# A change to a kernel

A Trainium2 kernel in raw Bass. Each change is traced through the code before it is run; then its result is given, and at the end why.

## The inputs

From the reference program:

~~~python
kernel_name = 'mk_adj_ffn_d1_adj_r2_f91e2a'
~~~

The reference program's inputs, by name, type and shape:

~~~text
x: float32 [64, 128, 384]
adj: float32 [64, 128, 128]
L0_gnn_Wq: float32 [384, 384]
L0_gnn_Wk: float32 [384, 384]
L0_gnn_Wv: float32 [384, 384]
L0_gnn_bv: float32 [384]
L0_gnn_Wo: float32 [384, 384]
L0_gnn_bo: float32 [384]
L0_ffn_router_w: float32 [4, 384]
L0_ffn_router_b: float32 [4]
L0_ffn_w1: float32 [4, 384, 768]
L0_ffn_b1: float32 [4, 768]
L0_ffn_w2: float32 [4, 768, 384]
L0_ffn_b2: float32 [4, 384]
L0_ffn_ln_g: float32 [384]
L0_ffn_ln_b: float32 [384]
~~~

## The kernel

This version passes the check below. Parts that the changes do not touch are left out, as marked.

~~~python
import math
from contextlib import ExitStack
import concourse.bass as bass
from concourse import mybir
F32 = mybir.dt.float32
F32R = mybir.dt.float32r
I32 = mybir.dt.int32
ALU = mybir.AluOpType
ACT = mybir.ActivationFunctionType
AX = mybir.AxisListType
P = 128
BANK = 512
# ... lines 13 to 18 left out
def reached(engine, semaphore, count):
    if not isinstance(count, int) or count > 0:
        engine.wait_ge(semaphore, count)
def gnn_moe_kernel(nc, x, adj, Wq, Wk, Wv, bv, Wo, bo, router_w, router_b, w1, b1, w2, b2, ln_g, ln_b, out):
    B, N, D = x.shape
    E, _, F = w1.shape
    HEAD = 32
    HEADS = D // HEAD
    DC = D // P
    FC = F // P
    QUAD = P // HEAD
# ... lines 30 to 32 left out
    PTC = HEADS * N // BANK
    HPB = BANK // N
    HALF = F // 2
# ... lines 36 to 39 left out
    FOLDED = N >> FOLDS
# ... lines 41 to 45 left out
    with ExitStack() as ctx:
        def sb(name, shape, dt=F32, to=ctx):
            return to.enter_context(nc.sbuf_tensor(name, shape, dt))
        def ps(name, shape, dt=F32):
            return ctx.enter_context(nc.psum_tensor(name, shape, dt))
        def sem(name):
            return ctx.enter_context(nc.semaphore(name))
        ident = sb("ident", [P, P])
# ... lines 54 to 66 left out
        s1 = ExitStack()
# ... lines 68 to 72 left out
        for m in range(2):
            wt_hi.append(sb(f"wt_hi{m}", [P, DC, D], F32R, s1))
            wt_lo.append(sb(f"wt_lo{m}", [P, DC, D], F32R, s1))
# ... lines 76 to 79 left out
        v_sb = [[sb(f"v_sb{p}{g}", [P, D], F32, s1) for g in range(2)] for p in range(2)]
# ... lines 81 to 85 left out
        wt_hi.append(sb("wt_hi2", [P, DC, D], F32R, s1))
        wt_lo.append(sb("wt_lo2", [P, DC, D], F32R, s1))
        xt_hi.append(sb("xt_hi1", [P, DC, 2 * N], F32R, s1))
        xt_lo.append(sb("xt_lo1", [P, DC, 2 * N], F32R, s1))
        adj_in = [sb(f"adj_in{p}", [P, 2, N], F32, s1) for p in range(2)]
        q_t.append(sb("q_t1", [P, DC, 2 * N], F32, s1))
        k_t.append(sb("k_t1", [P, DC, 2 * N], F32, s1))
# ... lines 93 to 95 left out
        att, prob = [], []
        for g in range(2):
            att.append(sb(f"att{g}", [P, HEADS, N], F32, s1))
            if g == 1:
# ... lines 100 to 110 stand in the diff
        wt_hi.append(sb("wt_hi3", [P, DC, D], F32R, s1))
# ... lines 112 to 117 stand in the diff
        sb("gap", [P, 640], F32, s1)
        rw_t = sb("rw_t", [P, DC, E], F32, s1)
# ... lines 120 to 128 left out
        part = sb("part", [P, HEADS, FOLDED + 1], F32, s1)
        heads = sb("heads", [P, 8, HEADS], F32, s1)
        neg_max, row_sum = [heads[:, g] for g in range(2)], [heads[:, 2 + g] for g in range(2)]
        folded, pad, guarded, inverse_sum = (heads[:, i] for i in range(4, 8))
# ... lines 133 to 148 left out
        xz.append(sb("xz1", [P, 2, D]))
        b2_wide = sb("b2_wide", [P, E, D])
        half_t = sb("half_t", [P, 2, HALF])
        xz.append(sb("xz2", [P, 2, D]))
        lng_wide = sb("lng_wide", [P, D])
        lnb_wide = sb("lnb_wide", [P, D])
        xz.append(sb("xz3", [P, 2, D]))
        under = {}
# ... lines 157 to 163 stand in the diff
        assert edge == 2 * E * FC * D
        bank = [ps(f"bank{i}", [P, BANK]) for i in range(8)]
# ... lines 166 to 176 left out
        xt_mm, xt_hi_done, xt_lo_done = sem("xt_mm"), sem("xt_hi_done"), sem("xt_lo_done")
        qk_mm, qk_done = sem("qk_mm"), sem("qk_done")
# ... lines 179 to 188 stand in the diff
        ut_mm, ut_taken, pooled_done = sem("ut_mm"), sem("ut_taken"), sem("pooled_done")
        ut_rounded, ut_split = sem("ut_rounded"), sem("ut_split")
        weighed_done, logit_mm, logits_taken, route_step, gap_done, tanh_gap, routed = sem("weighed_done"), sem("logit_mm"), sem("logits_taken"), sem("route_step"), sem("gap_done"), sem("tanh_gap"), sem("routed")
# ... lines 192 to 212 left out
        def has(n):
            return 0 <= n < B
# ... lines 215 to 224 left out
        def qk_count(h):
            return 2 * (min(h, B - 3) + 3)
# ... lines 227 to 253 left out
        def flat(v):
            return v.rearrange("p c n -> p (c n)")
# ... lines 256 to 266 left out
        def _(sp):
# ... lines 268 to 311 left out
            for h in STEPS:
# ... lines 313 to 330 left out
                if h == B - 1:
                    sp.wait_ge(o_mm, B - 2)
# ... lines 333 to 353 left out
            sp.wait_ge(wo_mm, B)
# ... lines 355 to 365 left out
            def load_rest():
                sp.wait_ge(logit_mm, 2)
# ... lines 368 to 388 left out
        def _(pe):
            def split_product(acc, lhs, rhs, start=True, stop=True):
                terms = [(a, b, c) for c in range(len(lhs)) for a, b in ((0, 0), (0, 1), (1, 0))]
                for n, (a, b, c) in enumerate(terms):
                    last = nc.tensor.matmul(acc, lhs[c][a], rhs[c][b], start=start and n == 0,
                                            stop=stop and n == len(terms) - 1)
                return last
            def transpose_weights(m):
                pe.wait_ge(w_loaded[m], 16)
                for dc in range(DC):
# ... lines 399 to 401 left out
                    for oc in range(DC):
                        last = nc.tensor.transpose(bank[n % 4][:, oc * P:(oc + 1) * P],
                                                   w_raw[m][:, oc, dc * P:(dc + 1) * P], ident[:])
                    last.then_inc(wt_mm, 1)
            def scores(n):
                p, cols = slot(n), slice((n % 2) * N, (n % 2 + 1) * N)
                reached(pe, qk_done, qk_count(2 * pair(n) - 1))
                reached(pe, max_done, QUAD * n)
                reached(pe, pt_act, 2 * (n - 1))
                reached(pe, pt_vec, n - 1)
                reached(pe, pooled_done, n - 3)
                for c in range(DC):
                    for r in range(QUAD):
                        rows = slice(HEAD * r, HEAD * (r + 1))
                        last = nc.tensor.matmul(bank[r][:, c * N:(c + 1) * N], q_t[p][rows, c, cols], k_t[p][rows, c, cols],
                                                start=True, stop=True)
                last.then_inc(s_mm, 1)
            def project_qk(h):
                m, t = h % 2, pair(h + 2)
                if h < 0:
# ... lines 422 to 430 stand in the diff
                    if oc > 0:
                        last.then_inc(qk_mm, 1)
            def project_v(n):
# ... lines 434 to 436 left out
                if n == B - 8:
                    pe.wait_ge(logits_taken, 1)
                reached(pe, xt_lo_done, n + 1)
                reached(pe, v_done, n)
                split_product(bank[7][:, 0:D], [(xt_hi[p][:, c, cols], xt_lo[p][:, c, cols]) for c in range(DC)],
                              [(wt_hi[2][:, c, :], wt_lo[2][:, c, :]) for c in range(DC)]).then_inc(v_mm, 1)
            def project_o(n):
                reached(pe, ot_lo_done, n + 1)
                reached(pe, xt_lo_done, min(n + 7, B))
                reached(pe, x1_done, n)
                g = n % 2
# ... lines 448 to 454 stand in the diff
                else:
                    reached(pe, pt_vec, n)
# ... lines 457 to 480 stand in the diff
                reached(pe, u_done, n + 1)
                reached(pe, max_done, QUAD * min(n + 4, B))
                reached(pe, pooled_done, n)
                for c in range(DC):
                    last = nc.tensor.transpose(bank[3][:, c * N:(c + 1) * N], xu[third(n)][:, n % 2, 1, c * P:(c + 1) * P], ident[:])
                last.then_inc(ut_mm, 1)
            def transpose_x(n):
# ... lines 488 to 490 left out
                for c in range(DC):
                    last = nc.tensor.transpose(bank[6][:, c * N:(c + 1) * N], xn[n % 2][:, c * P:(c + 1) * P], ident[:])
                last.then_inc(xt_mm, 1)
            def logits(half):
                pe.wait_ge(weighed_done, (half + 1) * DC)
                pe.wait_ge(const_ready, 1)
                reached(pe, logits_taken, half)
                for c in range(DC):
                    last = nc.tensor.matmul(logit_ps[half], ones[:], weighed[:, c].rearrange("p e b -> p (e b)"),
                                            start=c == 0, stop=c == DC - 1)
                last.then_inc(logit_mm, 1)
# ... lines 502 to 506 left out
            def first_layer(b, k, m, lap, e):
                i = b * K + k
                reached(pe, ut_split, b + 1)
                for s in range(2):
# ... lines 511 to 513 left out
                    last = split_product(hid_ps[k][s][:, 0:HALF], [(ut_in[m % 2][:, 0, c, :], ut_in[m % 2][:, 1, c, :]) for c in range(DC)],
                                         [tuple(w[:].rearrange("p e c f -> p (e c f)")[:, bass.ds(e * (DC * F) + (c * F + s * HALF), HALF)]
                                                for w in (w1_hi, w1_lo)) for c in range(DC)])
                last.then_inc(h_mm, 1)
            pe.wait_ge(ident_ready, 2)
            transpose_weights(0)
            for h in STEPS:
                if h == 0:
                    pe.wait_ge(wt_lo_done, 4 * DC)
                if has(h):
# ... lines 524 to 536 left out
                    transpose_u(B - 2)
                if h == B:
# ... lines 539 to 545 stand in the diff
                        project_o(h - 2)
                    if has(h - 1):
                        transpose_probs(h - 1, 0)
                        transpose_probs(h - 1, 1)
                    if has(h - 3):
# ... lines 551 to 557 stand in the diff
                        logits(0)
                    if has(h - 1):
                        attend(h - 1)
                    if has(h + 5):
# ... lines 562 to 567 left out
            def transpose_act(b, k):
# ... lines 569 to 573 left out
                    reached(pe, at_lo_done, 2 * i)
                for c in range(FC):
# ... lines 576 to 582 stand in the diff
                                               hid[k][:, c // DC, (c % DC) * P:(c % DC + 1) * P], ident[:])
                last.then_inc(at_mm, 1)
            def second_layer(b, k, m, e):
                i = b * K + k
# ... lines 587 to 594 stand in the diff
                    last = split_product(y_ps[m % 2][:, 0:D], [(hi[:, c, :], lo[:, c, :]) for c in chunks],
                                         [tuple(w.rearrange("p e c d -> p (e c d)")[:, bass.ds(e * (FC * D) + c * D, D)]
                                                for w in (w2_both[:, 1], w2_both[:, 0])) for c in chunks],
                                         start=k == 0 and s == 0, stop=k == K - 1 and s == 1)
                last.then_inc(y_mm, 1)
            def expert_step(b, m, lap):
                for k in range(K):
                    ahead = isinstance(b, int) and b == 0
# ... lines 603 to 611 left out
                    if isinstance(b, int) and (b, k) == (1, 0):
                        transpose_u(B - 1)
                    if graph(b, -1):
                        if isinstance(b, int) and b == 1 and k == 0:
                            pe.wait_ge(w2_loaded, 16 * 6)
                        second_layer(b - 1, k, m - 1, second_e)
                    if isinstance(b, int) and (b, k) == (1, 0):
# ... lines 619 to 621 left out
        def _(act):
            def round_weights(m):
                for n in range(m * DC, (m + 1) * DC):
                    act.wait_ge(wt_mm, n + 1)
# ... lines 626 to 635 stand in the diff
                nc.scalar.activation(xt_hi[p][:, :, cols], bank[6][:, 0:D].rearrange("p (c n) -> p c n", c=DC), ACT.Copy).then_inc(xt_hi_done, 1)
            def exps(n, quadrants):
                g = n % 2
                for r in quadrants:
                    reached(act, max_done, QUAD * n + r + 1)
                    if r == 0:
                        reached(act, pt_mm, PTC * (n - 1))
                        reached(act, guard_done, n - 1)
# ... lines 644 to 650 stand in the diff
                reached(act, ut_mm, n - 3)
                nc.scalar.activation(xu[p][:, g, 1, :], xu[p][:, g, 0, :], ACT.Identity, bias=shift2[g][:], scale=rs2[g][:]).then_inc(u_done, 1)
            def take_qk(h):
# ... lines 654 to 656 left out
                nc.scalar.activation(to[:, 0:2, :], bank[4][:].rearrange("p (c n) -> p c n", c=2), ACT.Copy, scale=scale).then_inc(qk_done, 1)
                reached(act, qk_mm, 2 * (h + 2) + 2)
                nc.scalar.activation(to[:, 2, :], bank[5][:, 0:2 * N], ACT.Copy, scale=scale).then_inc(qk_done, 1)
            def take_probs(n, c):
                reached(act, pt_mm, PTC * n + c + 1)
                nc.scalar.activation(pt[c][:], bank[c][:], ACT.Copy).then_inc(pt_act, 1)
            def take_u(n):
                g = n % 2
# ... lines 665 to 674 stand in the diff
                reached(act, xt_mm, n - 1)
                nc.scalar.activation(xn[g][:], x_in[slot(n)][:, g, :], ACT.Identity, bias=shift1[g][:], scale=rs1[g][:]).then_inc(xn_done, 1)
            def round_piece(j):
# ... lines 678 to 683 left out
                nc.scalar.activation(rounded, raw_piece.bitcast(F32), ACT.Copy).then_inc(piece_hi, 1)
            def load_w1_hi(e):
                act.dma_start(w1_hi[:, e].bitcast(F32), w1h_dram[e]).then_inc(w1h_loaded, 16)
            def load_w2(first, last):
                cols = slice(under[first][0], under[last][1])
# ... lines 689 to 716 left out
            def load_under_scores():
                act.wait_ge(s_mm, B)
                act.wait_ge(max_done, QUAD * B)
                act.wait_ge(exp_done, HEADS * (B - 1))
                act.wait_ge(fold_done, FOLDS * (B - 1))
                act.wait_ge(pt_mm, PTC * (B - 1))
                load_w2("adj", "prob0")
            def load_under_exps():
                act.wait_ge(exp_done, HEADS * B)
                act.wait_ge(fold_done, FOLDS * B)
                load_w2("att1", "fold")
            def load_under_probs():
# ... lines 729 to 735 stand in the diff
                reached(act, ut_loaded[m % 2], 16 * (2 * lap + m // 2 + 1))
                nc.scalar.activation(flat(ut_in[m % 2][:, 0]), flat(ut_in[m % 2][:, 1]).bitcast(F32), ACT.Copy).then_inc(ut_rounded, 1)
# ... lines 738 to 740 left out
            def choice(b, k):
                i = b * K + k
                cell = expert[0:1].rearrange("p b k -> p (b k)")
                cell = cell[:, i:i + 1] if isinstance(i, int) else cell[:, bass.ds(i, 1)]
# ... lines 745 to 769 left out
            for h in range(STEPS.start, B - 1):
# ... lines 771 to 774 left out
                if has(h + 4):
# ... lines 776 to 782 left out
                if has(h):
                    exps(h, (0, 1))
                if has(h - 3):
# ... lines 786 to 789 left out
                if has(h - 1):
                    take_probs(h - 1, 0)
# ... lines 792 to 799 stand in the diff
                    round_weights(0)
# ... lines 801 to 804 left out
                if has(h):
# ... lines 806 to 813 stand in the diff
            take_u(B - 4)
            load_under_exps()
# ... lines 816 to 822 stand in the diff
            normalise_x1(B - 2)
            take_u(B - 3)
            act.wait_ge(routed, 1)
            act.wait_ge(wo_mm, B)
# ... lines 827 to 829 left out
            def split_act_hi(b, k, m):
# ... lines 831 to 835 left out
                for s in range(2):
                    nc.scalar.activation(flat(hi[:, s * DC:(s + 1) * DC, :]), banks[s][:, 0:HALF],
                                         ACT.Copy, scale=gate_col[:, col, 1:2]).then_inc(at_hi_done, 1)
            def invert(b, k, e):
                i = b * K + k
                with act.If(e == MISH):
# ... lines 842 to 844 left out
                    if isinstance(b, int) and b == 0:
# ... lines 846 to 851 left out
            def expert_step(b, m, lap):
                for k in range(K):
# ... lines 854 to 861 left out
                    if isinstance(b, int) and (b, k) == (0, 1):
                        take_u(B - 1)
                    if isinstance(b, int) and (b, k) == (3, 0):
# ... lines 865 to 867 left out
                    if k == 0 and graph(b, 1) and not (isinstance(b, int) and b < 1):
# ... lines 869 to 871 left out
        def _(pool):
            nc.gpsimd.memset(ident[:], 0.0).then_inc(ident_ready, 1)
# ... lines 874 to 879 left out
            for e in range(E):
                nc.gpsimd.memset(e_wide[:, e:e + 1], float(e))
                last = nc.gpsimd.memset(e_less[:, e:e + 1], float(e - E))
            last.then_inc(const_ready, 1)
            pool.wait_ge(ident_ready, 1)
# ... lines 885 to 895 stand in the diff
                reached(pool, xn_done, n - 1)
# ... lines 897 to 900 left out
                nc.gpsimd.tensor_scalar(shift1[g][:], mv1[g][:, 0:1], rs1[g][:], -1.0, ALU.mult, ALU.mult).then_inc(rs1_ready, 1)
            def root2(n):
                g = n % 2
                reached(pool, mv2_ready, n + 1)
                reached(pool, u_done, n - 1)
                nc.gpsimd.tensor_scalar(rs2[g][:], mv2[g][:, 1:2], EPS, None, ALU.add).then_inc(rs2_eps, 1)
                pool.wait_ge(rs2_eps, n + 1)
                nc.gpsimd.tensor_tensor(rs2[g][:], rs2[g][:], neg_half[:], ALU.pow).then_inc(rs2_root, 1)
                pool.wait_ge(rs2_root, n + 1)
                nc.gpsimd.tensor_scalar(shift2[g][:], mv2[g][:, 0:1], rs2[g][:], -1.0, ALU.mult, ALU.mult).then_inc(rs2_ready, 1)
            def fold_scores(n):
                g = n % 2
                reached(pool, max_done, QUAD * (n + 1))
                reached(pool, folded_done, n)
                nc.gpsimd.tensor_scalar(part[:, :, FOLDED], neg_max[g][:], -1.0, None, ALU.mult).then_inc(extreme_done, 1)
                width = N // 2
                nc.gpsimd.tensor_tensor(fold[:], att[g][:, :, 0:width], att[g][:, :, width:N], ALU.add).then_inc(fold_done, 1)
                for level in range(1, FOLDS):
                    pool.wait_ge(fold_done, FOLDS * n + level)
                    width //= 2
                    to = part if level == FOLDS - 1 else fold
                    nc.gpsimd.tensor_tensor(to[:, :, 0:width], fold[:, :, 0:width], fold[:, :, width:2 * width], ALU.add).then_inc(fold_done, 1)
            def guard_sums(n):
# ... lines 924 to 932 stand in the diff
                nc.gpsimd.tensor_tensor(xu[p][:, g, 0, :], xu[p][:, g, 0, :], bo_wide[:], ALU.add).then_inc(xbo_done, 1)
# ... lines 934 to 955 stand in the diff
            root2(B - 1)
            pool.wait_ge(routed, 1)
            def expert_step(b, m, lap):
# ... lines 959 to 963 left out
                if graph(b, -1):
                    if isinstance(b, int) and b == 1:
# ... lines 966 to 973 left out
        def _(dve):
            def rest_of_weights(m):
                for n in range(m * DC, (m + 1) * DC):
                    dve.wait_ge(wt_hi_done, n + 1)
                    nc.vector.tensor_tensor(wt_lo[m][:, n % DC, :], bank[n % 4][:, 0:D],
                                            wt_hi[m][:, n % DC, :].bitcast(F32), ALU.subtract).then_inc(wt_lo_done, 1)
            def add_bias_and_max(n, quadrants):
                p, g = slot(n), n % 2
                for r in quadrants:
                    if r == 0:
                        reached(dve, adj_loaded[p], 16 * (pair(n) // 2 + 1))
                        reached(dve, exp_done, HEADS * (n - 1))
# ... lines 986 to 988 left out
                    for c in range(DC):
                        head = QUAD * c + r
                        last = nc.vector.tensor_tensor_reduce(out=att[g][:, head, :], in0=bank[r][:, c * N:(c + 1) * N], in1=adj_in[p][:, g, :],
                                                              scale=-1.0, scalar=HIGHEST, op0=ALU.add, op1=ALU.min,
                                                              accum_out=neg_max[g][:, head:head + 1])
                    last.then_inc(max_done, 1)
            def rest_of_x(n):
                p, cols = slot(n), slice((n % 2) * N, (n % 2 + 1) * N)
                reached(dve, xt_hi_done, n + 1)
                nc.vector.tensor_tensor(xt_lo[p][:, :, cols], bank[6][:, 0:D].rearrange("p (c n) -> p c n", c=DC),
                                        xt_hi[p][:, :, cols].bitcast(F32), ALU.subtract).then_inc(xt_lo_done, 1)
            def greatest_part(n):
# ... lines 1001 to 1014 stand in the diff
                reached(dve, xbo_done, n + 1)
                nc.vector.tensor_tensor(xu[p][:, g, 0, :], bank[6][:, 0:D], xu[p][:, g, 0, :], ALU.add).then_inc(x1_done, 1)
# ... lines 1017 to 1021 left out
            def take_probs(n, c=PTC - 1):
                reached(dve, pt_mm, PTC * n + c + 1)
                nc.vector.tensor_copy(pt[c][:], bank[c][:]).then_inc(pt_act if c < 2 else pt_vec, 1)
# ... lines 1025 to 1029 left out
                dve.wait_ge(st1_done, n + 1)
                nc.vector.bn_aggr(mv1[g][:], st1[g][:]).then_inc(mv1_ready, 1)
# ... lines 1032 to 1052 stand in the diff
                raw_piece, rounded = piece_tiles(j)
                dve.wait_ge(piece_hi, j + 1)
                nc.vector.tensor_tensor(raw_piece, raw_piece.bitcast(F32), rounded.bitcast(F32), ALU.subtract).then_inc(piece_lo, 1)
            def rest_of_ut(b, m, lap):
                reached(dve, ut_rounded, b + 1)
                raw_half = flat(ut_in[m % 2][:, 1])
                nc.vector.tensor_tensor(raw_half, raw_half.bitcast(F32), flat(ut_in[m % 2][:, 0]).bitcast(F32), ALU.subtract).then_inc(ut_split, 1)
# ... lines 1060 to 1064 left out
            def over_experts(v):
                return v.rearrange("p (b o) -> p b o", o=1).to_broadcast([P, ROUTED, E])
            def over_graphs(v):
                return v.rearrange("p (o e) -> p o e", o=1).to_broadcast([P, ROUTED, E])
            def weigh(half):
# ... lines 1070 to 1072 left out
                reached(dve, logit_mm, half)
                for c in range(DC):
                    nc.vector.tensor_tensor(weighed[:, c], rw_t[:, c, :].rearrange("p (e o) -> p e o", o=1).to_broadcast([P, E, ROUTED]),
                                            pooled[:, graphs, c].rearrange("p (o b) -> p o b", o=1).to_broadcast([P, E, ROUTED]),
                                            ALU.mult).then_inc(weighed_done, 1)
            def route_logits(half):
                dve.wait_ge(logit_mm, half + 1)
                nc.vector.tensor_tensor(logit[:], logit_ps[half].rearrange("p (e b) -> p b e", e=E), over_graphs(rb_wide[:]), ALU.add).then_inc(logits_taken, 1)
            def route_greatest(half, k):
                if k == 0:
                    dve.wait_ge(logits_taken, half + 1)
# ... lines 1084 to 1086 left out
            def route_expert(half, k):
# ... lines 1088 to 1091 left out
                if k == 1:
                    nc.vector.tensor_tensor(g_tmp[:, 0, :], top[:, 1, :], top[:, 0, :], ALU.subtract).then_inc(gap_done, 1)
# ... lines 1094 to 1100 left out
            def route_gates(half):
# ... lines 1102 to 1105 left out
                nc.vector.tensor_tensor(gate[:, graphs, :, 1], gate[:, graphs, :, 0], factor[:, 0].rearrange("p k b -> p b k"), ALU.mult).then_inc(routed, 1)
# ... lines 1107 to 1111 left out
            def take_hidden(b, k, m, lap, e):
# ... lines 1113 to 1115 left out
                g = g[:, 2 * i:2 * i + 2] if isinstance(i, int) else g[:, bass.ds(i * 2, 2)]
# ... lines 1117 to 1137 left out
            for h in range(STEPS.start, B - 1):
                if h == -4:
# ... lines 1140 to 1145 stand in the diff
                    rest_of_weights(1)
                    rest_of_weights(2)
# ... lines 1148 to 1154 stand in the diff
                    take_probs(h - 1)
                if has(h + 6):
# ... lines 1157 to 1159 left out
                if has(h - 3):
                    sum_nodes(h - 3)
# ... lines 1162 to 1171 stand in the diff
                    route_logits(0)
                if has(h):
# ... lines 1174 to 1190 stand in the diff
            dve.wait_ge(b1_loaded, 16)
            take_hidden(0, 0, 0, 0, choice(0, 0))
# ... lines 1193 to 1196 left out
            def split_act_lo(b, k, m):
# ... lines 1198 to 1200 left out
                for s in range(2):
                    reached(dve, at_hi_done, 2 * i + s + 1)
                    reached(dve, gate_copied, i + 1)
                    nc.vector.scalar_tensor_tensor(out=flat(lo[:, s * DC:(s + 1) * DC, :]), in0=banks[s][:, 0:HALF],
                                                   scalar=gate_col[:, col, 1:2], in1=flat(hi[:, s * DC:(s + 1) * DC, :]).bitcast(F32),
                                                   op0=ALU.mult, op1=ALU.subtract).then_inc(at_lo_done, 1)
            def add_output_bias(b, k, m, lap, e):
# ... lines 1208 to 1213 left out
                nc.vector.scalar_tensor_tensor(out=z, in0=b2_wide[:].rearrange("p e d -> p (e d)")[:, bass.ds(e * D, D)],
                                               scalar=gate_col[:, col, 0:1], in1=z, op0=ALU.mult, op1=ALU.add).then_inc(bias_done, 1)
            def activate_first(b, k, e):
                i = b * K + k
                with dve.If(e == SILU):
                    for s in range(2):
                        dve.wait_ge(tanh_done, 2 * i + s + 1)
                        nc.vector.scalar_tensor_tensor(out=hid[k][:, s], in0=half_t[:, s], scalar=1.0, in1=hid[k][:, s],
                                                       op0=ALU.add, op1=ALU.mult).then_inc(a_ready[k], 1)
                with dve.Else():
                    dve.nop()
            def activate_second(b, k, e):
                i = b * K + k
                with dve.If(e == MISH):
                    dve.wait_ge(seed_done, i + 1)
                    nc.vector.scalar_tensor_tensor(out=half_t[:], in0=half_t[:], scalar=1.0, in1=inverse[:],
                                                   op0=ALU.add, op1=ALU.mult).then_inc(miss_done, 1)
                    dve.wait_ge(miss_done, i + 1)
                    nc.vector.scalar_tensor_tensor(out=inverse[:], in0=half_t[:], scalar=2.0, in1=inverse[:],
                                                   op0=ALU.subtract, op1=ALU.mult).then_inc(newton_done, 1)
                    dve.wait_ge(newton_done, i + 1)
                    dve.wait_ge(miss2_done, i + 1)
                    nc.vector.scalar_tensor_tensor(out=inverse[:], in0=miss2[:], scalar=1.0, in1=inverse[:],
                                                   op0=ALU.add, op1=ALU.mult).then_inc(inverse_done, 1)
                    dve.wait_ge(inverse_done, i + 1)
                    for s in range(2):
                        nc.vector.scalar_tensor_tensor(out=hid[k][:, s], in0=inverse[:, s], scalar=0.5, in1=hid[k][:, s],
                                                       op0=ALU.add, op1=ALU.mult).then_inc(a_ready[k], 1)
# ... lines 1242 to 1245 left out
            def add_experts(b, m):
# ... lines 1247 to 1257 left out
                nc.vector.scalar_tensor_tensor(out=z, in0=z, scalar=mv_z[:, 0:1], in1=lng_wide[:], op0=ALU.subtract, op1=ALU.mult).then_inc(z_centred, 1)
            def finish(b, m):
# ... lines 1260 to 1263 left out
                nc.vector.scalar_tensor_tensor(out=z, in0=z, scalar=rs_z[:], in1=xz[m][:, 0, :], op0=ALU.mult, op1=ALU.add).then_inc(out_ready, 1)
# ... lines 1265 to 1316 left out
def kernel(**inputs):
# ... lines 1318 to 1322 left out
    for name in _INS:
        a = np.ascontiguousarray(inputs[name])
        arrays[f"in_{name}"] = a
        args.append(nc.dram_tensor(f"in_{name}", a.shape, mybir.dt.from_np(a.dtype), kind="ExternalInput").ap())
# ... lines 1327 to 1330 left out
~~~

## The check

Each version is built for the chip and then run in the instruction-level simulator with its race detector on. The run must end, and the outputs must be finite and agree with the reference within bounds. A version can fail by a data race, a semaphore race, a deadlock, NaN or inf, wrong values, a read of memory that it has not written, or a refusal by the build. The simulator fills memory that was never written with NaN and refuses most reads of bytes that still belong to an earlier tile. The race detector takes semaphore waits and drains, with what follows from them, as order. Queue order serves between TensorE's matmuls and transposes, except in the row-tile case below; on another engine it does not order a compute instruction's write after an earlier compute instruction's read, whatever the distance. It also counts as data races, when nothing orders them, two engines on one PSUM bank and 32-partition quadrant, reads included; two matmuls from different row tiles of one tiling mode into one bank and quadrant; and two Pool instructions in which different Q7 cores both read or both write the same 16 partitions, the cores being counted from each operand's start partition. A wait on an engine's compute instruction covers its earlier compute instructions. Most reads of SBUF or PSUM bytes last written under another tensor's name are refused, padding included.

## Change 1, to the kernel above

~~~diff
--- before.py
+++ after.py
@@ -100,11 +100,9 @@
                 fold = sb("fold", [P, HEADS, N // 2], F32, s1)
             prob.append(sb(f"prob{g}", [P, HEADS, N], F32, s1))
         pt = [sb(f"pt{c}", [P, BANK], F32, s1) for c in range(PTC)]
-        inv_t = sb("inv_t", [P, DC, N], F32, s1)
-        inv_sum = [sb(f"inv_sum{g}", [P, HEADS, HEAD], F32, s1) for g in range(2)]
-        ot, ot_hi, ot_lo = [], [], []
+        spare = sb("spare", [P, 4 * D], F32, s1)
+        ot_hi, ot_lo = [], []
         def attended(g):
-            ot.append(sb(f"ot{g}", [P, DC, N], F32, s1))
             ot_hi.append(sb(f"ot_hi{g}", [P, DC, N], F32R, s1))
             ot_lo.append(sb(f"ot_lo{g}", [P, DC, N], F32R, s1))
         attended(0)
@@ -112,6 +110,7 @@
         wt_lo.append(sb("wt_lo3", [P, DC, D], F32R, s1))
         xu = [sb(f"xu{p}", [P, 2, 2, D], F32, s1) for p in range(2)] + xu
         ut_out = [sb(f"ut_out{g}", [P, DC, N], F32, s1) for g in range(2)]
+        sb("gap2", [P, D], F32, s1)
         attended(1)
         ones = sb("ones", [P, P], F32, s1)
         weighed = sb("weighed", [P, DC, E, ROUTED], F32, s1)
@@ -157,7 +156,7 @@
         edge = 0
         for name, tiles in (("unused", (unused,)), ("qk0", (q_t[0], k_t[0])), ("wv", (wt_hi[2], wt_lo[2])), ("xt1", (xt_hi[1], xt_lo[1])), ("adj", adj_in),
                             ("qk1", (q_t[1], k_t[1])), ("att0", (att[0],)), ("prob0", (prob[0],)), ("att1", (att[1],)), ("fold", (fold,)),
-                            ("prob1", (prob[1],)), ("pt", pt), ("inv_t", (inv_t,)), ("inv_sum", inv_sum), ("ot0", (ot[0], ot_hi[0], ot_lo[0]))):
+                            ("prob1", (prob[1],)), ("pt", pt), ("spare", (spare,)), ("ot0", (ot_hi[0], ot_lo[0]))):
             width = sum(math.prod(tile[:].shape[1:]) for tile in tiles)
             under[name] = (edge, edge + width)
             edge += width
@@ -179,10 +178,10 @@
         v_mm, v_done = sem("v_mm"), sem("v_done")
         s_mm, max_done, exp_done = sem("s_mm"), sem("max_done"), sem("exp_done")
         fold_done, extreme_done, folded_done = sem("fold_done"), sem("extreme_done"), sem("folded_done")
-        pad_done, guard_done, inv12_done, inv_done = sem("pad_done"), sem("guard_done"), sem("inv12_done"), sem("inv_done")
+        pad_done, guard_done, inverse_ready = sem("pad_done"), sem("guard_done"), sem("inverse_ready")
+        scaled_pool, scaled_vec = sem("scaled_pool"), sem("scaled_vec")
         pt_mm, pt_act, pt_vec = sem("pt_mm"), sem("pt_act"), sem("pt_vec")
-        in_mm, inv_taken = sem("in_mm"), sem("inv_taken")
-        o_mm, ot_done, ot_hi_done, ot_lo_done = sem("o_mm"), sem("ot_done"), sem("ot_hi_done"), sem("ot_lo_done")
+        o_mm, ot_hi_done, ot_lo_done = sem("o_mm"), sem("ot_hi_done"), sem("ot_lo_done")
         wo_mm, xbo_done, x1_done = sem("wo_mm"), sem("xbo_done"), sem("x1_done")
         st2_done, mv2_ready = sem("st2_done"), sem("mv2_ready")
         rs2_eps, rs2_root, rs2_ready, u_done = sem("rs2_eps"), sem("rs2_root"), sem("rs2_ready"), sem("u_done")
@@ -422,9 +421,9 @@
                     pe.wait_ge(wt_lo_done, (m + 1) * DC)
                 reached(pe, xt_lo_done, 2 * t + 2)
                 reached(pe, qk_done, qk_count(h - 1))
-                reached(pe, ot_done, h - 1)
-                reached(pe, inv_taken, h - 1)
                 for oc in range(DC):
+                    if oc == 2:
+                        reached(pe, ot_lo_done, h - 1)
                     acc = bank[4 + oc // 2][:, (oc % 2) * 2 * N:(oc % 2 + 1) * 2 * N]
                     last = split_product(acc, [(wt_hi[m][:, c, oc * P:(oc + 1) * P], wt_lo[m][:, c, oc * P:(oc + 1) * P]) for c in range(DC)],
                                          [(xt_hi[t % 2][:, c, :], xt_lo[t % 2][:, c, :]) for c in range(DC)])
@@ -448,7 +447,10 @@
                 split_product(bank[6][:, 0:D], [(ot_hi[g][:, c, :], ot_lo[g][:, c, :]) for c in range(DC)],
                               [(wt_hi[3][:, c, :], wt_lo[3][:, c, :]) for c in range(DC)]).then_inc(wo_mm, 1)
             def transpose_probs(n, c):
-                reached(pe, exp_done, HEADS * n + HPB * (c + 1))
+                if c == 0:
+                    reached(pe, scaled_pool, n + 1)
+                else:
+                    reached(pe, scaled_vec, 2 * n + c)
                 reached(pe, max_done, QUAD * (n + 1) + c + 1 if has(n + 1) else QUAD * B)
                 if c < 2:
                     reached(pe, pt_act, 2 * (n - 1) + c + 1)
@@ -457,24 +459,17 @@
                 for i in range(HPB):
                     last = nc.tensor.transpose(bank[c][:, i * N:(i + 1) * N], prob[n % 2][:, c * HPB + i, :], ident[:])
                 last.then_inc(pt_mm, 1)
-            def spread_inverse(n):
-                reached(pe, inv_done, n + 1)
-                reached(pe, qk_done, qk_count(n + 1))
-                reached(pe, inv_taken, n)
-                for c in range(DC):
-                    last = nc.tensor.transpose(bank[5][:, c * N:(c + 1) * N], inv_sum[n % 2][:, QUAD * c:QUAD * (c + 1)].rearrange("p h d -> p (h d)"), ident[:])
-                last.then_inc(in_mm, 1)
             def attend(n):
                 p, g = slot(n), n % 2
                 reached(pe, pt_act, 2 * n + 2)
                 reached(pe, pt_vec, n + 1)
                 reached(pe, v_done, n + 1)
                 reached(pe, qk_done, qk_count(n + 1))
-                reached(pe, ot_done, n)
+                reached(pe, ot_lo_done, n)
                 for c in range(DC):
                     for r in range(QUAD):
                         hh, head = r * DC + c, QUAD * c + r
-                        last = nc.tensor.matmul(bank[4][HEAD * r:HEAD * (r + 1), c * N:(c + 1) * N], v_sb[p][g][:, head * HEAD:(head + 1) * HEAD],
+                        last = nc.tensor.matmul(bank[5][HEAD * r:HEAD * (r + 1), c * N:(c + 1) * N], v_sb[p][g][:, head * HEAD:(head + 1) * HEAD],
                                                 pt[hh // HPB][:, (hh % HPB) * N:(hh % HPB + 1) * N], start=True, stop=True)
                 last.then_inc(o_mm, 1)
             def transpose_u(n):
@@ -539,7 +534,6 @@
                     for c in range(PTC):
                         transpose_probs(B - 1, c)
                     project_o(B - 2)
-                    spread_inverse(B - 1)
                     attend(B - 1)
                 if h < B:
                     if has(h - 2):
@@ -551,7 +545,6 @@
                         transpose_u(h - 3)
                     if has(h - 1):
                         transpose_probs(h - 1, 2)
-                        spread_inverse(h - 1)
                     if has(h + 2):
                         project_v(h + 2)
                     if h == B - 11:
@@ -576,7 +569,7 @@
                     if c % DC == 0:
                         reached(pe, a_ready[k], 2 * b + c // DC + 1)
                         if isinstance(i, int) and i == 0:
-                            pe.wait_ge((pt_vec, inv_taken)[c // DC], B)
+                            pe.wait_ge((pt_vec, ot_lo_done)[c // DC], B)
                         if isinstance(i, int) and i == 1 and c == DC:
                             pe.wait_ge(pooled_done, B)
                     last = nc.tensor.transpose(banks[c // DC][:, (c % DC) * P:(c % DC + 1) * P],
@@ -587,8 +580,8 @@
                 hi, lo, _ = act_tiles(b, k)
                 if k == 0:
                     reached(pe, z_added, b - 1)
-                    if isinstance(b, int) and b < 2:
-                        pe.wait_ge((ot_done, logits_taken)[b], (B, 2)[b])
+                    if isinstance(b, int) and b == 1:
+                        pe.wait_ge(logits_taken, 2)
                 for s in range(2):
                     reached(pe, at_lo_done, 2 * i + s + 1)
                     chunks = range(s * DC, (s + 1) * DC)
@@ -626,10 +619,10 @@
                     nc.scalar.activation(wt_hi[m][:, n % DC, :], bank[n % 4][:, 0:D], ACT.Copy).then_inc(wt_hi_done, 1)
             def round_o(n):
                 g = n % 2
-                reached(act, ot_done, n + 1)
+                reached(act, o_mm, n + 1)
                 reached(act, wo_mm, n - 1)
                 reached(act, ot_lo_done, n - 1)
-                nc.scalar.activation(flat(ot_hi[g][:]), flat(ot[g][:]), ACT.Copy).then_inc(ot_hi_done, 1)
+                nc.scalar.activation(flat(ot_hi[g][:]), bank[5][:, 0:D], ACT.Copy).then_inc(ot_hi_done, 1)
             def round_x(n):
                 p, cols = slot(n), slice((n % 2) * N, (n % 2 + 1) * N)
                 reached(act, xt_mm, n + 1)
@@ -644,7 +637,7 @@
                     for c in range(DC):
                         hh, head = r * DC + c, QUAD * c + r
                         nc.scalar.activation(prob[g][:, hh, :], att[g][:, head, :], ACT.Exp, bias=neg_max[g][:, head:head + 1], scale=-1.0,
-                                             accum_out=row_sum[g][:, head:head + 1]).then_inc(exp_done, 1)
+                                             accum_out=row_sum[g][:, hh:hh + 1]).then_inc(exp_done, 1)
             def normalise_x1(n):
                 p, g = third(n), n % 2
                 reached(act, rs2_ready, n + 1)
@@ -665,10 +658,6 @@
                 reached(act, ut_mm, n + 1)
                 reached(act, ut_stored[g], 16 * (n // 2))
                 nc.scalar.activation(flat(ut_out[g][:]), bank[3][:, 0:D], ACT.Copy).then_inc(ut_taken, 1)
-            def take_inverse(n):
-                reached(act, in_mm, n + 1)
-                reached(act, ot_done, n)
-                nc.scalar.activation(flat(inv_t[:]), bank[5][:, 0:D], ACT.Copy).then_inc(inv_taken, 1)
             def normalise_x(n):
                 g = n % 2
                 reached(act, rs1_ready, n + 1)
@@ -729,7 +718,7 @@
                 act.wait_ge(pt_mm, PTC * B)
                 load_w2("prob1", "prob1")
             def load_under_attended():
-                act.wait_ge(ot_done, B)
+                act.wait_ge(o_mm, B)
                 act.wait_ge(wo_mm, B - 1)
                 load_w2("pt", "ot0")
             def round_ut(b, m, lap):
@@ -792,8 +781,6 @@
                     take_probs(h - 1, 1)
                 if has(h - 3):
                     take_u(h - 3)
-                if has(h - 1):
-                    take_inverse(h - 1)
                 if has(h + 5):
                     normalise_x(h + 5)
                 if h == -5:
@@ -806,8 +793,10 @@
                     exps(h, (2, 3))
             normalise_x1(B - 4)
             load_under_residuals()
-            exps(B - 1, (0, 1, 2, 3))
-            take_inverse(B - 2)
+            exps(B - 1, (0, 1, 2))
+            take_probs(B - 2, 0)
+            take_probs(B - 2, 1)
+            exps(B - 1, (3,))
             load_under_scores()
             take_probs(B - 1, 0)
             take_probs(B - 1, 1)
@@ -816,7 +805,6 @@
             round_ut(0, 0, 0)
             load_under_probs()
             nc.scalar.preload_act_table(ACT.Gelu)
-            take_inverse(B - 1)
             round_ut(1, 1, 0)
             normalise_x1(B - 3)
             load_under_attended()
@@ -885,11 +873,6 @@
             nc.gpsimd.affine_select(out=ident[:], in_=ident[:], compare_op=ALU.not_equal, fill=1.0, base=0,
                                     pattern=[[-1, P]], channel_multiplier=1).then_inc(ident_ready, 1)
             pool.wait_ge(const_ready, 1)
-            def rest_of_o(n):
-                g = n % 2
-                reached(pool, ot_hi_done, n + 1)
-                reached(pool, wo_mm, n - 1)
-                nc.gpsimd.tensor_tensor(flat(ot_lo[g][:]), flat(ot[g][:]), flat(ot_hi[g][:]).bitcast(F32), ALU.subtract).then_inc(ot_lo_done, 1)
             def root1(n):
                 g = n % 2
                 reached(pool, mv1_ready, n + 1)
@@ -924,9 +907,14 @@
                 reached(pool, folded_done, n + 1)
                 nc.gpsimd.tensor_scalar(pad[:], folded[:], 0.0, HUGE, ALU.is_equal, ALU.mult).then_inc(pad_done, 1)
                 reached(pool, exp_done, HEADS * (n + 1))
-                reached(pool, inv12_done, n)
+                reached(pool, inverse_ready, n)
                 pool.wait_ge(pad_done, n + 1)
                 nc.gpsimd.tensor_tensor(guarded[:], pad[:], row_sum[n % 2][:], ALU.add).then_inc(guard_done, 1)
+            def scale_probs(n):
+                reached(pool, inverse_ready, n + 1)
+                tile = prob[n % 2][:, 0:HPB, :]
+                nc.gpsimd.tensor_tensor(tile, tile, inverse_sum[:, 0:HPB].rearrange("p (h o) -> p h o", o=1).to_broadcast([P, HPB, N]),
+                                        ALU.mult).then_inc(scaled_pool, 1)
             def add_output_bias(n):
                 p, g = third(n), n % 2
                 reached(pool, xu_loaded[p], 16 * (pair(n) // 3 + 1))
@@ -934,22 +922,23 @@
             for h in range(STEPS.start, B):
                 if h >= B - 2:
                     root2(h - 3)
-                if 0 <= h - 2 < B - 3:
-                    rest_of_o(h - 2)
                 if has(h - 1):
                     guard_sums(h - 1)
+                if has(h - 3) and h < B - 2:
+                    root2(h - 3)
+                if has(h - 1):
+                    scale_probs(h - 1)
                 if h == 2:
                     pool.wait_ge(small_loaded, 16 * (2 + DC))
                 if has(h - 2):
                     add_output_bias(h - 2)
-                if has(h - 3) and h < B - 2:
-                    root2(h - 3)
                 if has(h):
                     fold_scores(h)
                 if has(h + 6):
                     root1(h + 6)
             add_output_bias(B - 2)
             guard_sums(B - 1)
+            scale_probs(B - 1)
             root2(B - 3)
             add_output_bias(B - 1)
             root2(B - 2)
@@ -1001,14 +990,17 @@
                 reached(dve, fold_done, FOLDS * (n + 1))
                 reached(dve, extreme_done, n + 1)
                 reached(dve, pad_done, n)
-                nc.vector.tensor_reduce(folded[:], part[:], AX.X, ALU.max).then_inc(folded_done, 1)
+                nc.vector.tensor_reduce(folded[:].rearrange("p (r c) -> p c r", r=QUAD), part[:].rearrange("p (c r) f -> p c r f", c=DC), AX.X, ALU.max).then_inc(folded_done, 1)
             def invert_sums(n):
-                g = n % 2
                 reached(dve, guard_done, n + 1)
-                nc.vector.reciprocal(inverse_sum[:], guarded[:]).then_inc(inv12_done, 1)
-                dve.wait_ge(inv12_done, n + 1)
-                nc.vector.tensor_reduce(inv_sum[g][:], inverse_sum[:].rearrange("p (h o i) -> p h o i", o=1, i=1).to_broadcast([P, HEADS, HEAD, 1]),
-                                        AX.X, ALU.max).then_inc(inv_done, 1)
+                reached(dve, scaled_pool, n)
+                reached(dve, scaled_vec, 2 * n)
+                nc.vector.reciprocal(inverse_sum[:], guarded[:]).then_inc(inverse_ready, 1)
+            def scale_probs(n, c):
+                dve.wait_ge(inverse_ready, n + 1)
+                tile = prob[n % 2][:, HPB * c:HPB * (c + 1), :]
+                nc.vector.tensor_tensor(tile, tile, inverse_sum[:, HPB * c:HPB * (c + 1)].rearrange("p (h o) -> p h o", o=1).to_broadcast([P, HPB, N]),
+                                        ALU.mult).then_inc(scaled_vec, 1)
             def residual(n):
                 p, g = third(n), n % 2
                 reached(dve, wo_mm, n + 1)
@@ -1032,21 +1024,20 @@
             def sum_nodes(n):
                 reached(dve, ut_taken, n + 1)
                 nc.vector.tensor_reduce(pooled[:, n, :], bank[3][:, 0:D].rearrange("p (c n) -> p c n", c=DC), AX.X, ALU.add).then_inc(pooled_done, 1)
-            def divide(n):
+            def rest_of_o(n):
                 g = n % 2
-                reached(dve, o_mm, n + 1)
-                reached(dve, inv_taken, n + 1)
-                reached(dve, ot_lo_done, n - 1)
-                nc.vector.tensor_tensor(flat(ot[g][:]), bank[4][:, 0:D], flat(inv_t[:]), ALU.mult).then_inc(ot_done, 1)
                 if n >= B - 3:
-                    dve.wait_ge(ot_done, n + 1)
+                    reached(dve, o_mm, n + 1)
                     reached(dve, wo_mm, n - 1)
-                    nc.vector.tensor_copy(flat(ot_hi[g][:]), flat(ot[g][:])).then_inc(ot_hi_done, 1)
-                    dve.wait_ge(ot_hi_done, n + 1)
-                    nc.vector.tensor_tensor(flat(ot_lo[g][:]), flat(ot[g][:]), flat(ot_hi[g][:]).bitcast(F32), ALU.subtract).then_inc(ot_lo_done, 1)
+                    nc.vector.tensor_copy(flat(ot_hi[g][:]), bank[5][:, 0:D]).then_inc(ot_hi_done, 1)
+                reached(dve, ot_hi_done, n + 1)
+                reached(dve, wo_mm, n - 1)
+                nc.vector.tensor_tensor(flat(ot_lo[g][:]), bank[5][:, 0:D], flat(ot_hi[g][:]).bitcast(F32), ALU.subtract).then_inc(ot_lo_done, 1)
             def take_v(n):
                 if n == 0:
                     dve.wait_ge(bv_loaded, 16)
+                if n == B - 9:
+                    dve.wait_ge(logit_mm, 1)
                 reached(dve, v_mm, n + 1)
                 nc.vector.tensor_tensor(v_sb[slot(n)][n % 2][:], bank[7][:, 0:D], bv_wide[:], ALU.add).then_inc(v_done, 1)
             def rest_of_piece(j):
@@ -1140,6 +1131,11 @@
                     rest_of_weights(0)
                 if has(h):
                     add_bias_and_max(h, (0, 1))
+                if 0 <= h - 2 < B - 3:
+                    rest_of_o(h - 2)
+                if has(h - 1):
+                    invert_sums(h - 1)
+                    scale_probs(h - 1, 1)
                 if has(h + 4):
                     rest_of_x(h + 4)
                 if h == -3:
@@ -1148,7 +1144,7 @@
                 if has(h):
                     add_bias_and_max(h, (2, 3))
                 if has(h - 1):
-                    invert_sums(h - 1)
+                    scale_probs(h - 1, 2)
                 if has(h - 2):
                     residual(h - 2)
                 if has(h - 1):
@@ -1162,10 +1158,10 @@
                 if piece(h) is not None:
                     rest_of_piece(piece(h))
                 route_first_half(h - (B - 10))
-                if has(h - 1):
-                    divide(h - 1)
                 if has(h + 2):
                     take_v(h + 2)
+                if h - 1 == B - 3:
+                    rest_of_o(h - 1)
                 if h == B - 12:
                     weigh(0)
                 if h == B - 11:
@@ -1174,17 +1170,20 @@
                     greatest_part(h)
             add_bias_and_max(B - 1, (0, 1, 2, 3))
             invert_sums(B - 2)
-            for c in range(PTC):
-                take_probs(B - 2, c)
+            scale_probs(B - 2, 1)
+            scale_probs(B - 2, 2)
             residual(B - 3)
-            divide(B - 2)
+            take_probs(B - 2)
             greatest_part(B - 1)
-            take_probs(B - 1)
+            rest_of_o(B - 2)
             invert_sums(B - 1)
-            rest_of_ut(0, 0, 0)
+            scale_probs(B - 1, 1)
+            scale_probs(B - 1, 2)
             sum_nodes(B - 4)
             residual(B - 2)
-            divide(B - 1)
+            take_probs(B - 1)
+            rest_of_ut(0, 0, 0)
+            rest_of_o(B - 1)
             rest_of_ut(1, 1, 0)
             dve.wait_ge(routed, 1)
             dve.wait_ge(o_mm, B)
~~~

### Trace

1. The diff, hunk by hunk.
 - Tiles: `inv_t`, `inv_sum`, `ot` go; `spare` [P,4*D] and `gap2` [P,D] come.
 - `under`: "inv_t" and "inv_sum" become "spare"; "ot0" loses `ot`.
 - Semaphores: `inv12_done`, `inv_done`, `in_mm`, `inv_taken`, `ot_done` go; `inverse_ready`, `scaled_pool`, `scaled_vec` come.
 - PE: `project_qk` waits `ot_lo_done` only at oc 2. `transpose_probs` waits on scaling. `spread_inverse` goes. `attend` writes bank 5. Two expert-phase waits change.
 - ACT: `round_o` reads bank 5; `row_sum` is indexed by hh; `take_inverse` goes; the tail gains `take_probs(B-2, 0/1)`; `load_under_attended` waits `o_mm`.
 - Pool: `rest_of_o` goes, `scale_probs` comes, `root2` moves.
 - DVE: `folded` is permuted, `invert_sums` shortened, `scale_probs` and `rest_of_o` come, `take_v` gets a wait, the tail is reordered.

2. Sizes. The assert `edge == 2*E*FC*D` and QUAD=4 with three-chunk idioms (`to[:, 2, :]`, `bank[5][:, 0:2*N]`) give DC=3, D=384, HEADS=12, N=128, PTC=3, HPB=4. Removed: 384 (`inv_t`) + 2\*12\*32=768 + `ot0` 384 = 1536 = 4*D. The `edge` sum stays. `ot1` held 384 and `gap2` holds 384 ahead of `ot_hi1`, so every later address is unchanged. `spare` and `gap2` have no reader.

3. Is the head order consistent? Scores put head 4c+r in bank r, column c. `exps` writes `prob[hh]`, hh=3r+c, and the sum now lands at `row_sum[hh]`. `part` stays in head order; `"p (c r) f -> p c r f"` reduced into `"p (r c) -> p c r"` sends head 4c+r to 3r+c. Head 5 (c=1, r=1) goes to 4 in both. `pad`, `guarded`, `inverse_sum` are then in hh order and the scales use hh slices 0:4, 4:8, 8:12. `neg_max` keeps head order for both users. The values agree with dividing afterwards.

4. Output mapping: `attend` writes `bank[5][32r.., c*N..]` from v head 4c+r and `pt` hh, so `ot_hi` gets the same layout as before. Pool operands of `scale_probs` are SBUF, as they must be since GpSimd cannot touch PSUM; `rest_of_o`, reading PSUM now, moved to DVE and takes only one PSUM input.

5. Bank 5. Before the expert phase, writers are `project_qk` oc 2 and `attend`; readers are `take_qk` on ACT, `round_o` on ACT, `rest_of_o` on DVE. `project_qk(5)` oc 2 waits `ot_lo_done` 4, so `rest_of_o(3)` has finished, and that waited `ot_hi_done` 4, so `round_o(3)` has too. `attend(4)` then waits `qk_done` of `qk_count(5)` and `ot_lo_done` 4. ACT's `round_o(n)` and DVE's `rest_of_o(n)` never read together, since DVE waits for `ot_hi_done` n+1. Before the expert phase, bank 4 now has only `project_qk` and `take_qk`, closed by `qk_count(h - 1)`.

6. `ot_hi` and `ot_lo` reuse. For n>=B-3 DVE writes `ot_hi[g]`, read by DVE's own `rest_of_o(n-2)`; queue order would not do. `reached(dve, wo_mm, n - 1)` does: `project_o(n-2)` waited `ot_lo_done` n-1. `ot_hi_done` changes incrementing engine at B-3; DVE had waited for B-3 in `rest_of_o(B-4)`, so its increment follows ACT's.

7. `prob` scaling in place. DVE read after write of `inverse_sum`: `dve.wait_ge(inverse_ready, n + 1)`. Pool waits the same. ACT's exps come before, through `exp_done` and `guard_done`. PE waits `scaled_pool` n+1, `scaled_vec` 2n+1, 2n+2: for n=0 these are 1, 1, 2. Overwriting `inverse_sum` waits `scaled_pool` n and `scaled_vec` 2n. `exps(n+2)` waits `pt_mm` 3(n+1), behind all three scales.

8. `pad` on Pool is rewritten after `folded_done` n+1. Does that cover the earlier read of `pad`? DVE ran `invert_sums(n-1)`, with its wait `guard_done` n, before `greatest_part(n)`; the moved order keeps this in the loop and in the tail.

9. Deadlock in a middle step, h. DVE: max(h,0/1), `rest_of_o(h-2)`, `invert_sums(h-1)`. It needs scores(h), `round_o(h-2)` and `guard_sums(h-1)`. The last needs exps(h-1) and `greatest_part(h-1)`, both of step h-1. Pool's `root2(h-3)` needs `mv2_ready` from after residual(h-3), which belongs to step h-1; the call lines for that aggregate are left out. PE `project_o(h-2)` precedes the transposes, so DVE reaches `residual(h-2)`.

10. A sharper question: `project_qk(h)` now needs `round_o(h-2)` on ACT and DVE's step h, while `take_qk(h)` on ACT needs `project_qk(h)`. If ACT called `take_qk(h)` before `round_o(h-2)`, or PE called `project_qk(h)` before `scores(h)`, the kernel would stop. Those call lines (771 to 789, 524 to 536) are left out. The printed `if has(h):` opens PE's step, and the first guard needing ungated negative h comes after it; no printed line shows a cycle. This stays open.

11. First trips: at h=1 `invert_sums(0)` waits `guard_done` 1 only. `rest_of_o(0)` comes at h=2, `attend(0)` at h=1. The indices cover 0..B-4 by the loop, B-3 in step B-2, then B-2, B-1: each once.

12. Tail. PE step B-1: transposes of B-2 need `scaled_pool` B-1 and `scaled_vec` up to 2B-2, served after DVE's four maxima. ACT does exps 0,1,2, both takes, exps 3; DVE does c=2. `attend(B-2)` sees `pt_act` 2B-2 and `pt_vec` B-1. Then `greatest_part(B-1)`, `rest_of_o(B-2)`, `invert_sums(B-1)`. Pool scales B-1 before `root2(B-3)`. PE does three transposes, `project_o(B-2)`, `attend(B-1)`; the last needs `pt_vec` B, and DVE gets there after `residual(B-2)`, which needs only `wo_mm` B-1. `sum_nodes(B-4)` needs ACT's `take_u(B-4)`, behind `take_probs(B-1, 1)`, whose `scaled_vec` precedes it. No cycle.

13. Loads. "pt".."ot0" go after `o_mm` B (pt read) and `wo_mm` B-1 (ot0's last use is B-2, B being even by the pairing). "prob1" waits `pt_mm` 3B, after the scales.

14. Logits: `take_v(B-9)` could meet `logits(0)`, if that output shares bank 7 (the declaration is left out), as PE issues it right after `project_v(B-9)`. `dve.wait_ge(logit_mm, 1)` closes that; `weigh(0)` ran one step before, so no cycle.

15. Expert phase: the transpose at i=0, c=DC now waits `ot_lo_done` B, fitting bank 5's last reader. The dropped `ot_done` B before `second_layer(0)` guarded bank 4, if `y_ps[0]` is there (declaration left out); bank 4's last reader is `take_qk(B-3)`, covered by the `qk_done` wait in `attend`.

16. Weighing: no printed line yields a race, a wrong value or a stale read. The riskiest new access is `attend` and `project_qk` sharing bank 5 with two readers, closed by `reached(pe, ot_lo_done, h - 1)` and `reached(pe, ot_lo_done, n)`. What remains is a possible cycle through unseen call order. A pass is the forecast.

Verdict before the run: it passes the check (chance of passing: 80 in 100).

### Result

The version passed the check.

## Why change 1 passed

A near version failed with a data race:

~~~text
PsumBankConflict: PSUM bank conflict (core 0): DVE READ(bank7) and the earlier PE WRITE(bank7) both use PSUM bank 7, partitions 0-31, and nothing orders them: the earlier instruction is PE instruction #4758 and engine DVE is only synchronized with PE instructions through #4755.
Prior Instruction I-7622 :  PE Matmult out=[dt.float32@bank7_set+384:[[512, 128], [1, 128]]] in=[dt.float32@weighed_set+256:[[384, 128], [1, 128]], dt.float32@ones_set:[[128, 128], [1, 128]]] start_tensor_calc=False stop_tensor_calc=True tile_size=(128, 128) tile_position=(0, 0)  update:S[logit_mm]++1
[cut]
~~~

From that version to this one:

~~~diff
--- before.py
+++ after.py
@@ -1037,4 +1037,6 @@
                 if n == 0:
                     dve.wait_ge(bv_loaded, 16)
+                if n == B - 9:
+                    dve.wait_ge(logit_mm, 1)
                 reached(dve, v_mm, n + 1)
                 nc.vector.tensor_tensor(v_sb[slot(n)][n % 2][:], bank[7][:, 0:D], bv_wide[:], ALU.add).then_inc(v_done, 1)
~~~

The change is most exposed in bank 7. Before it, `divide(h - 1)` stood ahead of `take_v(h + 2)` on DVE and waited for `o_mm`. PE issues `attend(h - 1)` after `logits(0)`, so that wait also covered the logit matmuls.

The change removes `divide`. In that step `take_v(B - 9)` would be left with `reached(dve, v_mm, n + 1)`. That covers `project_v(B - 9)`, but not `logits(0)`, which PE issues just after it.

The near version lacks only `if n == B - 9:` and `dve.wait_ge(logit_mm, 1)`. Its message names a DVE read of bank 7 against PE #4758, a matmul on `weighed_set` and `ones_set` that updates `logit_mm`, with DVE synchronised through #4755. `logits(0)` has three matmuls, so #4755 is likely the last one of `project_v(B - 9)`. The message gives only the bank for the DVE side, so `take_v(B - 9)` is the likely reader.

The message and the Trainium skill's PSUM page agree on the rule: two engines on one bank and 32-partition quadrant need an order, even at disjoint columns. The added wait supplies it. It cannot close a cycle, since `weigh(0)` runs one DVE step earlier.

On a chip. No chip run of this version is shown, and a pass in the simulator leaves that open.

The trace in hindsight. The forecast was right. Step 14 decided it: it found the bank 7 hazard and the closing wait, though on an omitted declaration; the near run's message confirms the bank. It did not name the `o_mm` wait in `divide` that had protected the read. Step 16 ranked bank 5 riskiest; the near run failed in bank 7.

Step 12 is false in "which needs only `wo_mm` B-1": `residual(B - 2)` also has `reached(dve, xbo_done, n + 1)`, which is B-1. `add_output_bias(B - 2)` stands on Pool before `guard_sums(B - 1)`, so no cycle follows.

Step 10 left a cycle through unseen call order open; the pass settles that for the simulator. Steps 9 and 15 also rested partly on omitted lines.

To carry over. When a change removes or moves a block on one engine, list which later PSUM reads relied on its waits. Check above all a bank that PE writes again for another purpose right after the matmul the reader waits for.
